# A change to a kernel

A Trainium2 kernel in raw Bass. Each change is traced through the code before it is run; then its result is given, and at the end why.

## The inputs

The reference program's inputs, by name, type and shape:

~~~text
L0_attn_x: float32 [8, 1024, 512]
L0_attn_Wq: float32 [512, 512]
L0_attn_bq: float32 [512]
L0_attn_Wk: float32 [512, 512]
L0_attn_bk: float32 [512]
L0_attn_Wv: float32 [512, 512]
L0_attn_bv: float32 [512]
L0_attn_q_conv: float32 [512, 4]
L0_attn_k_conv: float32 [512, 4]
L0_attn_v_conv: float32 [512, 4]
L0_attn_Wa: float32 [512, 16]
L0_attn_ba: float32 [16]
L0_attn_Wb: float32 [512, 16]
L0_attn_bb: float32 [16]
L0_attn_Wg: float32 [512, 512]
L0_attn_bg: float32 [512]
L0_attn_gn_scale: float32 [512]
L0_attn_gn_bias: float32 [512]
L0_attn_Wo: float32 [512, 512]
L0_attn_bo: float32 [512]
L0_ffn_W_r: float32 [512, 512]
L0_ffn_W_k: float32 [512, 512]
L0_ffn_W_v: float32 [512, 512]
L0_ffn_mu_r: float32 [512]
L0_ffn_mu_k: float32 [512]
~~~

## The kernel

This version passes the check below. Parts that the changes do not touch are left out, as marked.

~~~python
from contextlib import ExitStack
import concourse.bass as bass
from concourse import mybir
F32 = mybir.dt.float32
F32R = mybir.dt.float32r
ALU = mybir.AluOpType
ACT = mybir.ActivationFunctionType
P = 128
C = 512
KT = C // P
B, S = 8, 1024
TOK = 512
NT = B * S // TOK
TPB = S // TOK
H, HD = 16, 32
HG = P // HD
CH = 32
NCH = S // CH
CPT = TOK // CH
# ... lines 20 to 31 left out
    last = None
# ... lines 33 to 37 left out
def build_identity(nc, pool, ident, done):
    nc.gpsimd.memset(ident, 0.0).then_inc(done, 1)
    pool.wait_ge(done, 1)
    nc.gpsimd.affine_select(out=ident, in_=ident, compare_op=ALU.not_equal, fill=1.0, base=0,
                            pattern=[[-1, P]], channel_multiplier=1).then_inc(done, 1)
def ffn_phase(nc, tag, src, dst, w_dram, mu_dram):
    with ExitStack() as ctx:
        def sb(name, shape, dt=F32):
            return ctx.enter_context(nc.sbuf_tensor(f"{tag}_{name}", shape, dt))
        def sem(name):
            return nc.alloc_semaphore(f"{tag}_{name}")
# ... lines 49 to 53 left out
        xc = sb("xc", [P, KT, TOK])
# ... lines 55 to 69 left out
        ident, ones = sb("ident", [P, P]), sb("ones", [P, P])
        var_tok, std_tok, rstd_tok = (sb(n, [P, KT]) for n in ("var_tok", "std_tok", "rstd_tok"))
        rstd_diag = sb("rstd_diag", [P, KT, P])
        ps_mean = ctx.enter_context(nc.psum_tensor(f"{tag}_mean", [P, TOK], F32))
        ps_rstd = ctx.enter_context(nc.psum_tensor(f"{tag}_rstd", [P, TOK], F32))
# ... lines 75 to 80 left out
        squared, halved2, summed2, var_done = sem("squared"), sem("halved2"), sem("summed2"), sem("var_done")
        ident_step, inverted, diagonal, spread = sem("ident_step"), sem("inverted"), sem("diagonal"), sem("spread")
# ... lines 83 to 127 left out
        def _(dve):
# ... lines 129 to 139 left out
            def weight_low(n, half):
                dve.wait_ge(w_high[n], 1)
                ks = slice(2 * half, 2 * half + 2)
# ... lines 143 to 149 left out
            def centre(t):
                dve.wait_ge(mean_done, t + 1)
                nc.vector.tensor_tensor(xc[:], x[:], ps_mean[:].unsqueeze(1).to_broadcast([P, KT, TOK]),
# ... lines 153 to 162 left out
            def deviations(t, ps_var=ps_mean):
# ... lines 164 to 168 left out
                nc.vector.tensor_tensor(rstd_diag[:], ident[:].unsqueeze(1).to_broadcast([P, KT, P]),
                                        rstd_tok[:].unsqueeze(2).to_broadcast([P, KT, P]), ALU.mult).then_inc(diagonal, 1)
            def normalise(t):
# ... lines 172 to 175 left out
                nc.vector.tensor_tensor(xn[:, :, 1:TOK + 1], xc[:], ps_rstd[:].unsqueeze(1).to_broadcast([P, KT, TOK]),
# ... lines 177 to 218 left out
            def first_centre():
                dve.wait_ge(mean_done, 1)
                for k in range(KT):
                    nc.vector.tensor_tensor(xc[:, k, :], x[:, k, :], ps_mean[:], ALU.subtract).then_inc(
                        centred0 if k < KT - 1 else centred, 1)
            def first_squares():
                for j in range(2):
                    if j == 0:
                        dve.wait_ge(squared0, 2)
                    else:
                        dve.wait_ge(squared, 1)
# ... lines 230 to 233 left out
            def first_mix(k):
                last = k == KT - 1
                nc.vector.tensor_tensor(xn[:, k, 1:TOK + 1], xc[:, k, :], ps_rstd[:], ALU.mult).then_inc(
# ... lines 237 to 265 left out
            dve.wait_ge(ident_step, 2)
# ... lines 267 to 286 left out
        def _(pool):
            def squares(t):
                pool.wait_ge(squared, t + 1)
# ... lines 290 to 292 left out
            def slot(t, more):
# ... lines 294 to 297 left out
                for m in range(KT):
# ... lines 299 to 302 left out
                    elif not more:
                        added.then_inc(out_piece, 1)
            build_identity(nc, pool, ident[:], ident_step)
# ... lines 306 to 309 left out
        def _(act):
            def square(t):
                act.wait_ge(centred, t + 1)
                nc.scalar.activation(diff[:], xc[:], ACT.Square).then_inc(squared, 1)
            def deviation(t):
                act.wait_ge(var_copied, t + 1)
                nc.scalar.activation(std_tok[:], var_tok[:], ACT.Sqrt).then_inc(std_ready, 1)
# ... lines 317 to 326 left out
            def activated(t, m):
# ... lines 328 to 332 left out
                nc.scalar.activation(act2[:, m, :], act2[:, m, :], ACT.Square).then_inc(act_sq, 1)
# ... lines 334 to 355 left out
            def first_squares():
                for k in range(KT):
# ... lines 358 to 361 left out
                    nc.scalar.activation(diff[:, k, :], xc[:, k, :], ACT.Square).then_inc(
                        squared0 if k < KT - 1 else squared, 1)
# ... lines 364 to 381 left out
        def _(pe):
# ... lines 383 to 385 left out
            def var(t):
                pe.wait_ge(summed2, t)
                for j in range(KT):
                    last = nc.tensor.matmul(ps_mean[:, j:j + 1], sum2[:, j * P:(j + 1) * P], mean_w[:, 0:1], start=(j == 0),
                                            stop=True, skip_group_check=True)
# ... lines 391 to 395 left out
            def project(t, n, nth, m, done):
# ... lines 397 to 404 left out
                elif m == 2:
# ... lines 406 to 412 left out
            def first_var():
                for i in range(2):
                    pe.wait_ge(squares0, i + 1)
                    for j in range(KT):
                        last = nc.tensor.matmul(ps_rstd[:, j:j + 1], half2[:, i, j * P:(j + 1) * P], mean_w[:, 0:1],
                                                start=(i == 0 and j == 0), stop=True, skip_group_check=True)
# ... lines 419 to 427 left out
                    for m in range(KT):
                        last = product(nc, ring[m][:], *W["r"], m, mix_h["r"], mix_l["r"], tiles=(k,))
                        if k == KT - 1:
                            last.then_inc(r_done, 1)
            def slot(t, more, first=False):
                if first:
                    first_r()
                else:
                    if more:
                        mean(t + 1)
                    for m in range(KT):
                        project(t, "r", 0, m, r_done)
                project(t, "k", 1, 0, k_done)
                if more:
                    var(t + 1)
                project(t, "k", 1, 1, k_done)
                if more:
                    spread_rstd(t + 1)
                for m in range(2, KT):
                    project(t, "k", 1, m, k_done)
                pe.wait_ge(w_split["v"], 2)
                pe.wait_ge(gated, KT * t + KT)
                pe.wait_ge(relued, KT * t + 2)
                for k in range(2):
                    pe.wait_ge(act_low, KT * t + k + 1)
                    for m in range(KT):
                        product(nc, ring[(8 + m) % 6][:], *W["v"], m, act_h, act_l, tiles=(k,))
                pe.wait_ge(act_low, KT * t + KT)
                for m in range(KT):
                    product(nc, ring[(8 + m) % 6][:], *W["v"], m, act_h, act_l, tiles=(2, 3)).then_inc(v_done, 1)
            pe.wait_ge(consts, 1)
            first_mean()
            first_var()
            spread_rstd(0)
            slot(0, True, first=True)
            with pe.Fori(1, NT - 1) as t:
                slot(t, True)
            slot(NT - 1, False)
def attn_in_phase(nc, tag, src, streams, coeffs, last_decay, gate_dram, w_dram, wab_dram, bias_dram, ab_bias_dram, conv_dram):
    with ExitStack() as ctx:
        def sb(name, shape, dt=F32):
            return ctx.enter_context(nc.sbuf_tensor(f"{tag}_{name}", shape, dt))
        def pb(name):
            return ctx.enter_context(nc.psum_tensor(f"{tag}_ps_{name}", [P, TOK], F32))
        def sem(name):
            return nc.alloc_semaphore(f"{tag}_{name}")
        HROWS = slice(2 * H, 4 * H)
        BROWS = slice(4 * H, 6 * H)
        W = {n: (sb(f"w{n}h", [P, KT, C], F32R), sb(f"w{n}l", [P, KT, C], F32R)) for n in "qkvg"}
        wab_h, wab_l = sb("wab_h", [P, KT, P], F32R), sb("wab_l", [P, KT, P], F32R)
        bias = sb("bias", [P, 4, KT])
        ab_bias = sb("ab_bias", [P, 1])
# ... lines 480 to 492 stand in the diff
        var_tok, std_tok, rstd_tok = (sb(n, [P, KT]) for n in ("var_tok", "std_tok", "rstd_tok"))
        rstd_diag = sb("rstd_diag", [P, KT, P])
        padded = [sb(f"padded{r}", [P, TOK + TAPS - 1]) for r in range(3)]
        tail = sb("tail", [P, 3 * KT, TAPS - 1])
        bias_tap = sb("bias_tap", [P, 3 * KT])
# ... lines 498 to 504 stand in the diff
        flat = buf[:].rearrange("p c s g i -> p (c s g i)")
        stage = {n: flat[:, s * KT * C:(s + 1) * KT * C].rearrange("p (k n) -> p k n", k=KT) for s, n in enumerate("qkv")}
        stage["g"] = gate[:]
        wab_in, wab_pad = sb("wab_in", [P, KT, 2 * H]), conv[0][:].rearrange("p (k n) -> p k n", k=KT)
        ps_mean, ps_rstd, ps_rows, ps_ab = pb("mean"), pb("rstd"), pb("rows"), pb("ab")
        ring = [pb(f"ring{n}") for n in range(4)]
        w_loaded = {n: sem(f"w{n}_loaded") for n in "qkvg"}
        w_high, w_split = {n: sem(f"w{n}_high") for n in "qkvg"}, {n: sem(f"w{n}_split") for n in "qkvg"}
        ab_loaded, ab_placed, ab_split, bias_loaded, padded_w = (
            sem("ab_loaded"), sem("ab_placed"), sem("ab_split"), sem("bias_loaded"), sem("padded_w"))
        heads_selected, ready, mask_ready = sem("heads_selected"), sem("ready"), sem("mask_ready")
        x_loaded, gate_stored = sem("x_loaded"), sem("gate_stored")
        stored = [sem(f"stored{n}") for n in "qkv"]
        halved, summed, mean_done, centred = sem("halved"), sem("summed"), sem("mean_done"), sem("centred")
        squared, halved2, summed2, var_done = sem("squared"), sem("halved2"), sem("summed2"), sem("var_done")
        ident_step, inverted, diagonal, spread_done = sem("ident_step"), sem("inverted"), sem("diagonal"), sem("spread_done")
        var_copied, std_ready, norm_step = sem("var_copied"), sem("std_ready"), sem("norm_step")
        x_high, x_low = sem("x_high"), sem("x_low")
        group_done, ab_done, alpha_ready, beta_ready = sem("group_done"), sem("ab_done"), sem("alpha_ready"), sem("beta_ready")
# ... lines 524 to 529 stand in the diff
        gate_ready, ends_ready, taps_ready = sem("gate_ready"), sem("ends_ready"), sem("taps_ready")
        D_STEPS, D_UNITS, P_STEPS, P_UNITS = TAPS + 1, 8, 2 * TAPS, 4
        COEFF_DMAS = 16 * 7
        def dve_unit(u):
            return u // 3 * 2 + u % 3
        def wait_convolved(eng, t, u):
            if u % 3 == 2:
                eng.wait_ge(pool_conv, P_STEPS * (P_UNITS * t + u // 3 + 1))
            else:
                eng.wait_ge(conv_step, D_STEPS * (D_UNITS * t + dve_unit(u) + 1))
        block = ctx.enter_context(nc.Block())
        @block.sync
        def _(sp):
            sp.dma_start(x[:], src[0, :, :, :]).then_inc(x_loaded, 16)
            sp.dma_start(stage["q"], w_dram["q"]).then_inc(w_loaded["q"], 16)
            sp.dma_start(wab_in[:], wab_dram).then_inc(ab_loaded, 16)
            sp.wait_ge(padded_w, 1)
            for n in range(2):
                for r in range(2):
                    rows = slice((2 + 2 * n + r) * H, (3 + 2 * n + r) * H)
                    sp.dma_start(ab_bias[rows, :], ab_bias_dram[n * H:(n + 1) * H, :].rearrange("(g h) o -> h g o", h=HG),
                                 allow_slow_non_contiguous=True).then_inc(ab_loaded, 16)
            for n in "kvg":
                sp.dma_start(stage[n], w_dram[n]).then_inc(w_loaded[n], 16)
            for dst, s in ((bias[:], bias_dram), (taps[:], conv_dram)):
                sp.dma_start(dst, s).then_inc(bias_loaded, 16)
            def load_x(t):
                sp.wait_ge(centred, t)
                sp.dma_start(x[:], src[t, :, :, :]).then_inc(x_loaded, 16)
            def store_stream(t, j):
                sp.dma_start(streams[bass.ds(t * CPT, CPT), :, j * KT * CH:(j + 1) * KT * CH].rearrange("c p f -> p c f"),
                             buf[:, :, j, :, :].rearrange("p c g i -> p c (g i)")).then_inc(stored[j], 16)
            def store_rows(pair, s, k, tile, row):
                sp.dma_start(coeffs[bass.ds(pair, 1), s % 2 * CPT:(s % 2 + 1) * CPT, k, s // 2, :, :].rearrange("a c r i -> r (a c) i"),
                             tile[row:row + H, :].rearrange("r (c i) -> r c i", i=CH)).then_inc(coeff_stored, 16)
            def slot(pair, s, ahead):
                t = pair * 4 + s
                if ahead:
                    load_x(t + 2)
                for j in range(3):
                    sp.wait_ge(silued, 12 * t + 4 * j + 4)
                    store_stream(t, j)
                    if j == 1:
                        sp.wait_ge(ends_ready, t + 1)
                        store_rows(pair, s, K_DECAY, decay, 2 * H)
                        sp.dma_start(last_decay.rearrange("h g n -> (h g) n")[:, bass.ds(t * CPT, CPT)],
                                     gamma_end[2 * H:3 * H, :]).then_inc(coeff_stored, 16)
                sp.wait_ge(gate_ready, KT * t + 2 * KT)
                sp.dma_start(gate_dram[bass.ds(t, 1), :, :, :].rearrange("a p k n -> (a p) k n"), gate[:]).then_inc(gate_stored, 16)
                sp.wait_ge(norm_ready, t + 1)
                store_rows(pair, s, K_QNORM, inv_norm, 2 * H)
                store_rows(pair, s, K_KNORM, inv_norm, 3 * H)
                sp.wait_ge(beta_scaled, t + 1)
                store_rows(pair, s, K_BETA, beta, 3 * H)
                sp.wait_ge(gamma_scaled, t + 1)
                store_rows(pair, s, K_QDECAY, gamma_norm, 2 * H)
                store_rows(pair, s, K_KDECAY, gamma_norm, 3 * H)
            load_x(1)
            with sp.Fori(0, PAIRS - 1) as pair:
                for s in range(4):
                    slot(pair, s, True)
            for s in range(4):
                slot(PAIRS - 1, s, s < 2)
            for j in range(3):
                sp.wait_ge(stored[j], 16 * NT)
            sp.wait_ge(gate_stored, 16 * NT)
            sp.wait_ge(coeff_stored, COEFF_DMAS * NT)
        @block.vector
        def _(dve):
            nc.vector.memset(ab_bias[:], 0.0).then_inc(padded_w, 1)
            nc.vector.memset(mean_w[:], 1.0 / C)
# ... lines 601 to 606 stand in the diff
            dve.wait_ge(mask_ready, 1)
            nc.vector.memset(not_first[:, 0:TOK:CH], 0.0)
            nc.vector.memset(start_mask[:, 0:NT:TPB, :, :], 0.0).then_inc(mask_ready, 1)
            dve.wait_ge(mask_ready, 2)
            def weight_high(n):
                dve.wait_ge(w_loaded[n], 16)
                nc.vector.tensor_copy(W[n][0][:], stage[n]).then_inc(w_high[n], 1)
            def weight_low(n):
# ... lines 615 to 624 stand in the diff
                for n in range(2):
                    for r in range(2):
                        cols = slice((2 + 2 * n + r) * H, (3 + 2 * n + r) * H)
                        last = nc.vector.tensor_copy(wab_pad[:, :, cols].rearrange("p k (h g) -> p k h g", h=HG),
                                                     wab_in[:, :, n * H:(n + 1) * H].rearrange("p k (g h) -> p k h g", h=HG))
                last.then_inc(ab_placed, 1)
                dve.wait_ge(ab_placed, 1)
                nc.vector.tensor_copy(wab_h[:], wab_pad).then_inc(ab_placed, 1)
                dve.wait_ge(ab_placed, 2)
                nc.vector.tensor_tensor(wab_l[:], wab_pad, wab_h[:].bitcast(F32), ALU.subtract).then_inc(ab_split, 1)
            def bias_taps():
                dve.wait_ge(bias_loaded, 32)
                nc.vector.tensor_tensor(bias_tap[:].rearrange("p (j k) -> p j k", k=KT), bias[:, 0:3, :], taps[:, :, :, TAPS - 1],
                                        ALU.mult).then_inc(taps_ready, 1)
            def sums(t):
                dve.wait_ge(x_loaded, 16 * t + 16)
                nc.vector.tensor_tensor(half[:], x[:, 0:2, :], x[:, 2:4, :], ALU.add).then_inc(halved, 1)
                dve.wait_ge(halved, t + 1)
                nc.vector.tensor_tensor(sum1[:], half[:, 0, :], half[:, 1, :], ALU.add).then_inc(summed, 1)
            def centre(t):
                dve.wait_ge(mean_done, t + 1)
                nc.vector.tensor_tensor(xc[:], x[:], ps_mean[:].unsqueeze(1).to_broadcast([P, KT, TOK]),
                                        ALU.subtract).then_inc(centred, 1)
            def deviations(t):
                dve.wait_ge(var_done, t + 1)
                nc.vector.tensor_scalar_add(var_tok[:], ps_mean[:, 0:KT], LN_EPS).then_inc(var_copied, 1)
                dve.wait_ge(std_ready, t + 1)
                nc.vector.reciprocal(rstd_tok[:], std_tok[:]).then_inc(inverted, 1)
                dve.wait_ge(inverted, t + 1)
                nc.vector.tensor_tensor(rstd_diag[:], ident[:].unsqueeze(1).to_broadcast([P, KT, P]),
                                        rstd_tok[:].unsqueeze(2).to_broadcast([P, KT, P]), ALU.mult).then_inc(diagonal, 1)
            def normalise(t):
                dve.wait_ge(spread_done, t + 1)
                nc.vector.tensor_tensor(xc[:], xc[:], ps_rstd[:].unsqueeze(1).to_broadcast([P, KT, TOK]),
                                        ALU.mult).then_inc(norm_step, 1)
            def low(t, s):
                dve.wait_ge(x_high, t + 1)
                nc.vector.tensor_tensor(xl[s][:], xc[:], xh[s][:].bitcast(F32), ALU.subtract).then_inc(x_low, 1)
            def mask_tails(t):
                dve.wait_ge(conv_step, D_STEPS * D_UNITS * t)
                dve.wait_ge(pool_conv, P_STEPS * P_UNITS * t)
                nc.vector.tensor_tensor(tail[:].unsqueeze(1), tail[:].unsqueeze(1), start_mask[:, bass.ds(t, 1), :, :],
                                        ALU.mult).then_inc(tails_masked, 1)
                dve.wait_ge(tails_masked, t + 1)
            def convolve(t, u):
                pad, out = padded[u % 3], conv[u % 3]
                at = D_STEPS * (D_UNITS * t + dve_unit(u))
                dve.wait_ge(biased, 12 * t + u + 1)
                nc.vector.tensor_copy(pad[:, 0:TAPS - 1], tail[:, u, :]).then_inc(conv_step, 1)
                dve.wait_ge(conv_step, at + 1)
                nc.vector.tensor_copy(tail[:, u, :], pad[:, TOK:TOK + TAPS - 1]).then_inc(conv_step, 1)
                for n in range(TAPS - 1):
                    dve.wait_ge(conv_step, at + 2 + n)
                    nc.vector.scalar_tensor_tensor(out=out[:], in0=pad[:, n:n + TOK], scalar=taps[:, u // KT, u % KT, n:n + 1],
                                                   in1=out[:], op0=ALU.mult, op1=ALU.add).then_inc(conv_step, 1)
            def decays(t):
                dve.wait_ge(alpha_ready, t + 1)
                dve.wait_ge(coeff_stored, COEFF_DMAS * t)
                nc.vector.tensor_tensor(decay[HROWS, :], alpha[HROWS, :], not_first[HROWS, :], ALU.mult).then_inc(decay_ready, 1)
                dve.wait_ge(decay_ready, t + 1)
                nc.vector.tensor_tensor(alpha[HROWS, :], alpha[HROWS, :], decay[HROWS, :], ALU.subtract).then_inc(first_ready, 1)
                dve.wait_ge(first_ready, t + 1)
                nc.vector.tensor_tensor_scan(gamma[HROWS, :], decay[HROWS, :], alpha[HROWS, :], 0.0, ALU.mult,
                                             ALU.add).then_inc(scanned, 1)
# ... lines 689 to 696 stand in the diff
                dve.wait_ge(beta_ready, t + 1)
                nc.vector.tensor_tensor(beta[HROWS, :], beta[HROWS, :], inv_norm[HROWS, :], ALU.mult).then_inc(beta_scaled, 1)
                nc.vector.tensor_tensor(gamma_norm[HROWS, :], gamma[HROWS, :], inv_norm[HROWS, :], ALU.mult).then_inc(gamma_scaled, 1)
            def slot(t, s, ahead):
                mask_tails(t)
                if ahead:
                    centre(t + 1)
                for u in (0, 1, 3, 4):
                    convolve(t, u)
                decays(t)
                if ahead == 2:
                    sums(t + 2)
                convolve(t, 6)
                if ahead:
                    deviations(t + 1)
                convolve(t, 7)
                if ahead:
                    normalise(t + 1)
                convolve(t, 9)
                if ahead:
                    low(t + 1, 1 - s)
                convolve(t, 10)
                norms(t)
            sums(0)
            weight_high("q")
            centre(0)
            weight_low("q")
            weight_high("k")
            select_heads()
            dve.wait_ge(ident_step, 2)
            deviations(0)
            weight_low("k")
            normalise(0)
            place_ab()
            low(0, 0)
            sums(1)
            bias_taps()
            with dve.Fori(0, NT // 2 - 1) as r:
                slot(2 * r, 0, 2)
                slot(2 * r + 1, 1, 2)
            slot(NT - 2, 0, 1)
            slot(NT - 1, 1, 0)
        @block.gpsimd
        def _(pool):
            build_identity(nc, pool, ident[:], ident_step)
            def weight_low(n):
                pool.wait_ge(w_high[n], 1)
                nc.gpsimd.tensor_tensor(W[n][1][:], stage[n], W[n][0][:].bitcast(F32), ALU.subtract).then_inc(w_split[n], 1)
            def squares(t):
                pool.wait_ge(squared, t + 1)
                nc.gpsimd.tensor_tensor(half2[:], sq[:, 0:2, :], sq[:, 2:4, :], ALU.add).then_inc(halved2, 1)
                pool.wait_ge(halved2, t + 1)
                nc.gpsimd.tensor_tensor(sum2[:], half2[:, 0, :], half2[:, 1, :], ALU.add).then_inc(summed2, 1)
            def convolve(t, u):
                at = P_STEPS * (P_UNITS * t + u // 3)
                pad, out = padded[2], conv[2]
                def turn():
                    pool.sem_inc(pool_turns, 1)
                pool.wait_ge(biased, 12 * t + u + 1)
                turn()
                nc.gpsimd.tensor_copy(pad[:, 0:TAPS - 1], tail[:, u, :]).then_inc(pool_conv, 1)
                pool.wait_ge(pool_conv, at + 1)
                turn()
                nc.gpsimd.tensor_copy(tail[:, u, :], pad[:, TOK:TOK + TAPS - 1]).then_inc(pool_conv, 1)
                for n in range(TAPS - 1):
                    pool.wait_ge(pool_conv, at + 2 + 2 * n)
                    turn()
                    nc.gpsimd.tensor_scalar(term[:], pad[:, n:n + TOK], taps[:, u // KT, u % KT, n:n + 1], 1.0,
                                            ALU.mult, ALU.mult).then_inc(pool_conv, 1)
                    pool.wait_ge(pool_conv, at + 3 + 2 * n)
                    nc.gpsimd.tensor_tensor(out[:], out[:], term[:], ALU.add).then_inc(pool_conv, 1)
            def slot(t, more):
                pool.wait_ge(tails_masked, t + 1)
                if more:
                    squares(t + 1)
                for u in (2, 5, 8, 11):
                    convolve(t, u)
            squares(0)
            weight_low("v")
            weight_low("g")
            with pool.Fori(0, NT - 1) as t:
                slot(t, True)
            slot(NT - 1, False)
        @block.scalar
# ... lines 781 to 787 stand in the diff
            def high(t, s):
                act.wait_ge(norm_step, t + 1)
                if not isinstance(t, int) or t > 1:
                    act.wait_ge(group_done, 16 * (t - 1))
                nc.scalar.activation(xh[s][:], xc[:], ACT.Copy).then_inc(x_high, 1)
            def shift(t, u):
                act.wait_ge(group_done, 16 * t + u + 1)
                if u >= 3:
                    wait_convolved(act, t, u - 3)
                nc.scalar.activation(padded[u % 3][:, TAPS - 1:], ring[u % 4][:], ACT.Identity,
                                     bias=bias[:, u // KT, u % KT:u % KT + 1])
                if u < 3:
                    act.wait_ge(silued, 12 * t)
                else:
                    act.wait_ge(silued, 12 * t + u - 2)
                nc.scalar.activation(conv[u % 3][:], ring[u % 4][:], ACT.Identity, bias=bias_tap[:, u:u + 1],
                                     scale=taps[:, u // KT, u % KT, TAPS - 1:TAPS]).then_inc(biased, 1)
            def silu(t, u, more):
                j, m = divmod(u, KT)
                wait_convolved(act, t, u)
                if m == 0:
                    act.wait_ge(stored[j], 16 * t)
                    for n in "qkv"[j * 3:]:
                        act.wait_ge(w_split[n], 1)
                view = buf[:, :, j, m, :]
# ... lines 813 to 825 stand in the diff
                    act.wait_ge(heads_summed, 8 * t)
                    square(t + 1)
                for u in range(12):
                    shift(t, u)
                    if u > 1:
                        silu(t, u - 2, more)
                    if u == 4:
                        act.wait_ge(ab_done, t + 1)
                        act.wait_ge(coeff_stored, COEFF_DMAS * t)
                        nc.scalar.activation(alpha[HROWS, :], ps_ab[HROWS, :], ACT.Sigmoid,
                                             bias=ab_bias[HROWS, :]).then_inc(alpha_ready, 1)
                        nc.scalar.activation(beta[HROWS, :], ps_ab[BROWS, :], ACT.Sigmoid,
                                             bias=ab_bias[BROWS, :]).then_inc(beta_ready, 1)
                    if more and u == 7:
                        deviation(t + 1)
# ... lines 841 to 847 stand in the diff
                for m in range(KT):
                    if m == 2:
                        silu(t, 11, more)
                    act.wait_ge(group_done, 16 * t + 12 + m + 1)
                    nc.scalar.activation(gate[:, m, :], ring[m][:], ACT.Silu, bias=bias[:, 3, m:m + 1]).then_inc(gate_ready, 1)
            def weight_high(n):
                act.wait_ge(w_loaded[n], 16)
                nc.scalar.activation(W[n][0][:], stage[n], ACT.Copy).then_inc(w_high[n], 1)
            act.wait_ge(ready, 1)
            act.sem_inc(gate_ready, KT)
            square(0)
            weight_high("v")
            deviation(0)
            weight_high("g")
            high(0, 0)
            act.wait_ge(taps_ready, 1)
            with act.Fori(0, NT // 2 - 1) as r:
                slot(2 * r, 0, True)
                slot(2 * r + 1, 1, True)
            slot(NT - 2, 0, True)
            slot(NT - 1, 1, False)
        @block.tensor
        def _(pe):
            def mean(t):
                pe.wait_ge(summed, t + 1)
                nc.tensor.matmul(ps_mean[:], mean_w[:], sum1[:], start=True, stop=True).then_inc(mean_done, 1)
            def var(t):
                pe.wait_ge(summed2, t + 1)
                for j in range(KT):
                    last = nc.tensor.matmul(ps_mean[:, j:j + 1], sum2[:, j * P:(j + 1) * P], mean_w[:, 0:1], start=(j == 0),
                                            stop=True, skip_group_check=True)
                last.then_inc(var_done, 1)
            def spread_rstd(t):
# ... lines 881 to 892 stand in the diff
                pe.wait_ge(ab_split, 1)
                product(nc, ps_ab[:], wab_h, wab_l, 0, xh[s], xl[s]).then_inc(ab_done, 1)
                for u in range(16):
                    j, m = divmod(u, KT)
                    if m == 0:
                        pe.wait_ge(w_split["qkvg"[j]], 1)
                    if more and u == 1:
                        mean(t + 1)
                    if u < 4:
                        pe.wait_ge(gate_ready, KT * t + u + 1)
                    else:
                        pe.wait_ge(biased, 12 * t + u - 3)
# ... lines 905 to 912 stand in the diff
                        spread_rstd(t + 1)
            pe.wait_ge(ready, 1)
            mean(0)
            var(0)
            spread_rstd(0)
            with pe.Fori(0, NT // 2 - 1) as r:
                slot(2 * r, 0, True)
                slot(2 * r + 1, 1, True)
            slot(NT - 2, 0, True)
            slot(NT - 1, 1, False)
DELTA, IN_BLOCK, OFF_BLOCK = range(3)
BLOCK = 4
PAIRS = B // 2
G = 2 * KT
def recurrence_masks():
    import numpy as np
    j, i = np.arange(P)[:, None] % CH, np.arange(CH)[None, :]
    kinds = [i == j, (i > j) & (i // BLOCK == j // BLOCK), (i > j) & (i // BLOCK != j // BLOCK)]
    return np.stack([np.tile(k, (1, G)) for k in kinds], axis=1).astype(np.float32)
def recurrence_phase(nc, tag, streams, coeffs, last_decay, masks_dram, o_all, parts):
    with ExitStack() as ctx:
        def sb(name, shape, dt=F32):
            return ctx.enter_context(nc.sbuf_tensor(f"{tag}_{name}", shape, dt))
        def pb(name, width):
            t = ctx.enter_context(nc.psum_tensor(f"{tag}_ps_{name}", [P, G * width * CH], F32))
            return t[:].rearrange("p (g w i) -> p g w i", g=G, i=CH)
        def sem(name):
            return nc.alloc_semaphore(f"{tag}_{name}")
        tile = [P, G, CH]
        pair = [P, 2, G, CH]
        flat = "p g i -> p (g i)"
        masks = sb("masks", [P, 3, G * CH])
        early = [sb(f"early{s}", [P, 4, 2, KT, CH]) for s in range(2)]
        k_in = [sb(f"k_in{s}", [P, 2, KT, CH]) for s in range(2)]
        qkv = [sb(f"qkv{s}", [P, 2, 3, KT, CH]) for s in range(2)]
        late = [sb(f"late{s}", [P, 2, 2, KT, CH]) for s in range(2)]
        end_decay = sb("end_decay", [P, KT, B, NCH])
        qk_pe = sb("qk_pe", [P, 2, 2, KT, CH])
        kb = sb("kb", tile)
        dmat, d_norm, kb_t = sb("dmat", tile), sb("d_norm", pair), sb("kb_t", tile)
        d_pair, gqk = sb("d_pair", pair), sb("gqk", pair)
        kwp_next = [sb(f"kwp_next{s}", pair) for s in range(PAIRS)]
        kwp = sb("kwp", pair)
        a_pair, a_in_t, a2_t = sb("a_pair", pair), sb("a_in_t", tile), sb("a2_t", tile)
        tg = sb("tg", pair)
        tf, f_t = sb("tf", pair), sb("f_t", tile)
        yf, f2_t = sb("yf", pair), sb("f2_t", tile)
        f4_t, y2, inv_t = sb("f4_t", tile), sb("y2", tile), sb("inv_t", tile)
        state = sb("state", [P, B, KT, CH])
        state_t, s_decayed = sb("state_t", tile), sb("s_decayed", tile)
        z_t, z, u = sb("z_t", tile), sb("z", tile), sb("u", tile)
        ps_scores, ps_a, ps_tg, ps_f, ps_f2 = pb("scores", 2), pb("a", 2), pb("tg", 2), pb("f", 2), pb("f2", 2)
# ... lines 965 to 984 left out
        EARLY_LOADS, LATE_LOADS = 16 * (HG + 1), 16 * (HG + 1)
# ... lines 986 to 993 left out
        def coeff_rows(h, p, c, first, n):
            rows = coeffs[p, bass.ds(c, 1), first:first + n, :, h * KT:(h + 1) * KT, :]
            return rows.rearrange("a k b g i -> (a k b) (g i)").unsqueeze(0).to_broadcast([HD, 2 * n, KT * CH])
        def load_late(eng, p, c, s):
            for h in range(HG):
                eng.dma_start(late[s][h * HD:(h + 1) * HD].rearrange("p k b g i -> p (k b) (g i)"),
                              coeff_rows(h, p, c, K_QDECAY, 2)).then_inc(late_loaded[s], 16)
            eng.dma_start(qkv[s][:].rearrange("p b s g i -> p b (s g i)"), chunk_rows(p, c)).then_inc(late_loaded[s], 16)
        def load_qk(eng, p, c):
            eng.dma_start(qk_pe[:].rearrange("p b s g i -> p b (s g i)"),
                          chunk_rows(p, c)[:, :, 0:2 * KT * CH]).then_inc(qk_loaded, 16)
        block = ctx.enter_context(nc.Block())
        @block.sync
        def _(sp):
            def load_early(p, c, s):
                for h in range(HG):
                    sp.dma_start(early[s][h * HD:(h + 1) * HD].rearrange("p k b g i -> p (k b) (g i)"),
                                 coeff_rows(h, p, c, K_DECAY, 4)).then_inc(early_loaded[s], 16)
                sp.dma_start(k_in[s][:].rearrange("p b g i -> p b (g i)"),
                             chunk_rows(p, c)[:, :, NK_ * KT * CH:(NK_ + 1) * KT * CH]).then_inc(early_loaded[s], 16)
# ... lines 1014 to 1021 left out
            def slot(p, c):
# ... lines 1023 to 1028 left out
                elif n + 3 == STEPS:
# ... lines 1030 to 1046 left out
        def _(pool):
# ... lines 1048 to 1055 left out
            def scale_more(m, s, s4):
# ... lines 1057 to 1065 left out
                nc.gpsimd.tensor_tensor(d_pair[:], d_norm[:, 1].unsqueeze(1).to_broadcast(pair),
                                        masks[:, IN_BLOCK:OFF_BLOCK + 1, :].rearrange("p w (g i) -> p w g i", i=CH),
# ... lines 1068 to 1071 left out
                nc.gpsimd.tensor_tensor(kwp_next[s4][:, 0], kb_t[:], dmat[:, :, CH - 1:CH].to_broadcast(tile), mul).then_inc(kw_ready, 1)
            def first_inverse(m):
# ... lines 1074 to 1076 left out
                nc.gpsimd.tensor_tensor(tg[:, 0], masks[:, DELTA, :].rearrange("p (g i) -> p g i", i=CH), a_pair[:, 0],
                                        ALU.subtract).then_inc(t2_ready, 1)
            def decay_state(n, p, c):
                pool.wait_ge(state_ready, STATE_0 + n)
                nc.gpsimd.tensor_tensor(s_decayed[:].rearrange("p (b g) i -> p b g i", b=2), state[:, 2 * p:2 * p + 2],
                                        end_decay[:, :, 2 * p:2 * p + 2, bass.ds(c, 1)].rearrange("p g b c -> p b g c")
                                        .to_broadcast([P, 2, KT, CH]), mul).then_inc(sdec_ready, 1)
# ... lines 1084 to 1103 left out
            pool.wait_ge(end_loaded, 16 * HG)
            def slot(p, c):
# ... lines 1106 to 1109 left out
                elif n + 3 == STEPS:
# ... lines 1111 to 1257 left out
        def _(act):
# ... lines 1259 to 1267 left out
            def output(n, p, c):
                act.wait_ge(wrote, n + 1)
                nc.scalar.activation(o_all[:, 2 * p:2 * p + 2, :, bass.ds(c * CH, CH)],
# ... lines 1271 to 1282 left out
            for h in range(HG):
                act.dma_start(end_decay[h * HD:(h + 1) * HD].rearrange("p g b c -> p (g b c)"),
                              last_decay[h].rearrange("g n -> (g n)").unsqueeze(0).to_broadcast([HD, B * NCH * KT])).then_inc(end_loaded, 16)
# ... lines 1286 to 1303 left out
        def _(pe):
            def per_head(out, lhs_t, rhs, done, firsts=(0,)):
                if done is not scores_done:
                    pe.sem_inc(pe_turns, 1)
                for g in range(G):
                    for h in range(HG):
                        rows = slice(h * HD, (h + 1) * HD)
                        last = nc.tensor.matmul(out(rows, g), lhs_t(rows, g), rhs(rows, g), start=g in firsts,
                                                stop=True, skip_group_check=True)
# ... lines 1313 to 1394 left out
def attn_out_phase(nc, tag, o_all, parts, gate_dram, src, dst, wo_dram, vec_dram):
    with ExitStack() as ctx:
        def sb(name, shape, dt=F32):
            return ctx.enter_context(nc.sbuf_tensor(f"{tag}_{name}", shape, dt))
        def sem(name):
            return nc.alloc_semaphore(f"{tag}_{name}")
# ... lines 1401 to 1420 left out
        stat_step, partial_done, head_summed, rooted, scaled = (
            sem("stat_step"), sem("partial_done"), sem("head_summed"), sem("rooted"), sem("scaled"))
# ... lines 1423 to 1457 left out
        def _(dve):
# ... lines 1459 to 1484 left out
            def head_scale(b):
                dve.wait_ge(rooted, b + 1)
# ... lines 1487 to 1521 left out
            for t in range(NT):
                b, s = divmod(t, TPB)
                for m in range(KT):
# ... lines 1525 to 1528 left out
                    elif m < 2 and b + 3 - (s == 0) < B:
# ... lines 1530 to 1538 left out
        def _(pool):
            view = head_mean[:].rearrange("p (h d) -> p h d", h=HG)
            nc.gpsimd.memset(head_mean[:], 1.0 / HD).then_inc(pool_step, 1)
            pool.wait_ge(pool_step, 1)
            nc.gpsimd.affine_select(out=view, in_=view, compare_op=ALU.is_ge, fill=0.0, base=0,
                                    pattern=[[-HD, HG], [0, HD]], channel_multiplier=1).then_inc(pool_step, 1)
            pool.wait_ge(pool_step, 2)
            nc.gpsimd.affine_select(out=view, in_=view, compare_op=ALU.is_ge, fill=0.0, base=HD - 1,
                                    pattern=[[HD, HG], [0, HD]], channel_multiplier=-1).then_inc(pool_step, 1)
# ... lines 1548 to 1557 left out
        def _(act):
            def root(b):
                act.wait_ge(stat_step, 11 * b + 8)
                nc.scalar.activation(std[:], var[:], ACT.Sqrt).then_inc(rooted, 1)
            def norm(t, g):
                b = t // TPB
                act.wait_ge(scaled, b + 1)
                view = o_tile(t)[:, g, :]
                nc.scalar.activation(view, view, ACT.Identity, bias=shift[:, b, g:g + 1], scale=scale[:, b, g:g + 1]).then_inc(normed, 1)
# ... lines 1567 to 1571 left out
            root(0)
# ... lines 1573 to 1577 left out
            root(1)
            for t in range(NT):
# ... lines 1580 to 1585 left out
                if s == 1 and b + 2 < B:
                    root(b + 2)
# ... lines 1588 to 1617 left out
def macaron_block(nc, x, masks, ffn_w, ffn_mu, attn_w, wab, attn_bias, ab_bias, taps, wo, out_vec, out):
# ... lines 1619 to 1621 left out
    streams = nc.dram_tensor("streams", [B * NCH, P, 3 * KT * CH], F32).ap()
    coeffs = nc.dram_tensor("coeffs", [PAIRS, NCH, 6, 2, H, CH], F32).ap()
    last_decay = nc.dram_tensor("last_decay", [HG, KT, B * NCH], F32).ap()
# ... lines 1625 to 1671 left out
~~~

## The check

Each version is built for the chip and then run in the instruction-level simulator with its race detector on. The run must end, and the outputs must be finite and agree with the reference within bounds. A version can fail by a data race, a semaphore race, a deadlock, NaN or inf, wrong values, a read of memory that it has not written, or a refusal by the build. The simulator fills memory that was never written with NaN and refuses most reads of bytes that still belong to an earlier tile.

## Change 1, to the kernel above

~~~diff
--- before.py
+++ after.py
@@ -480,13 +480,13 @@
         taps = sb("taps", [P, 3, KT, TAPS])
         mean_w = sb("mean_w", [P, P])
         start_mask = sb("start_mask", [P, NT, 3 * KT, TAPS - 1])
-        head_sum = sb("head_sum", [P, 2 * KT, P])
+        head_sum, in_rows = sb("head_sum", [P, 2, HD]), sb("in_rows", [P, P])
         not_first = sb("not_first", [P, TOK])
         x = sb("x", [P, KT, TOK])
         xc = sb("xc", [P, KT, TOK])
         xh = [sb(f"xh{s}", [P, KT, TOK], F32R) for s in range(2)]
         xl = [sb(f"xl{s}", [P, KT, TOK], F32R) for s in range(2)]
-        sq = sb("sq", [P, 4, TOK])
+        sq = sb("sq", [P, 5, TOK])
         half, half2 = sb("half", [P, 2, TOK]), sb("half2", [P, 2, TOK])
         sum1, sum2 = sb("sum1", [P, TOK]), sb("sum2", [P, TOK])
         ident, ones = sb("ident", [P, P]), sb("ones", [P, P])
@@ -498,7 +498,8 @@
         term = sb("term", [P, TOK])
         conv = [sb(f"conv{r}", [P, TOK]) for r in range(3)]
         alpha, beta, inv_norm = sb("alpha", [P, TOK]), sb("beta", [P, TOK]), sb("inv_norm", [P, TOK])
-        decay, gamma, gamma_norm = sb("decay", [P, TOK]), sb("gamma", [P, TOK]), sb("gamma_norm", [P, TOK])
+        decay, gamma, root = sb("decay", [P, TOK]), sb("gamma", [P, TOK]), sb("root", [P, TOK])
+        gamma_norm = alpha
         gamma_end = sb("gamma_end", [P, CPT])
         buf = sb("buf", [P, CPT, 3, KT, CH])
         gate = sb("gate", [P, KT, TOK])
@@ -524,6 +525,7 @@
         biased, conv_step, silued = sem("biased"), sem("conv_step"), sem("silued")
         pool_conv, tails_masked, pool_turns = sem("pool_conv"), sem("tails_masked"), sem("pool_turns")
         q_squared, heads_summed, rooted = sem("q_squared"), sem("heads_summed"), sem("rooted")
+        rows_ordered = sem("rows_ordered")
         decay_ready, first_ready, scanned, padded_norm, norm_ready = (
             sem("decay_ready"), sem("first_ready"), sem("scanned"), sem("padded_norm"), sem("norm_ready"))
         gamma_scaled, beta_scaled, coeff_stored = sem("gamma_scaled"), sem("beta_scaled"), sem("coeff_stored")
@@ -601,6 +603,7 @@
             nc.vector.memset(ones[:], 1.0).then_inc(ready, 1)
             nc.vector.memset(tail[:], 0.0)
             nc.vector.memset(head_sum[:], 0.0)
+            nc.vector.memset(in_rows[:], 0.0)
             nc.vector.memset(wab_pad, 0.0)
             nc.vector.memset(not_first[:], 1.0)
             nc.vector.memset(start_mask[:], 1.0).then_inc(mask_ready, 1)
@@ -615,10 +618,13 @@
                 dve.wait_ge(w_high[n], 1)
                 nc.vector.tensor_tensor(W[n][1][:], stage[n], W[n][0][:].bitcast(F32), ALU.subtract).then_inc(w_split[n], 1)
             def select_heads():
-                for n in range(2 * KT):
+                for j in range(2):
                     for h in range(HG):
-                        col = (2 + n // KT) * H + h * KT + n % KT
-                        last = nc.vector.memset(head_sum[h * HD:(h + 1) * HD, n, col:col + 1], 1.0)
+                        nc.vector.memset(head_sum[h * HD:(h + 1) * HD, j, j * HG + h:j * HG + h + 1], 1.0)
+                cols = in_rows[:, 2 * H:4 * H].rearrange("p (j h g) -> p j h g", j=2, h=HG)
+                for m in range(KT):
+                    rows = slice(m * HD, (m + 1) * HD)
+                    last = nc.vector.tensor_copy(cols[rows, :, :, m], ident[rows, m * HD:m * HD + 2 * HG].rearrange("p (j h) -> p j h", j=2))
                 last.then_inc(heads_selected, 1)
             def place_ab():
                 dve.wait_ge(ab_loaded, 16 * 5)
@@ -689,8 +695,8 @@
                 dve.wait_ge(scanned, t + 1)
                 nc.vector.tensor_copy(gamma_end[HROWS, :], gamma[HROWS, CH - 1:TOK:CH]).then_inc(ends_ready, 1)
             def norms(t):
-                dve.wait_ge(rooted, t + 1)
-                nc.vector.tensor_scalar_add(inv_norm[HROWS, :], inv_norm[HROWS, :], 1e-6).then_inc(padded_norm, 1)
+                dve.wait_ge(rows_ordered, t + 1)
+                nc.vector.tensor_scalar_add(inv_norm[HROWS, :], ps_rows[HROWS, :], 1e-6).then_inc(padded_norm, 1)
                 dve.wait_ge(padded_norm, t + 1)
                 nc.vector.reciprocal(inv_norm[HROWS, :], inv_norm[HROWS, :]).then_inc(norm_ready, 1)
                 dve.wait_ge(norm_ready, t + 1)
@@ -781,7 +787,7 @@
         def _(act):
             def square(t):
                 act.wait_ge(centred, t + 1)
-                nc.scalar.activation(sq[:], xc[:], ACT.Square).then_inc(squared, 1)
+                nc.scalar.activation(sq[:, 0:KT, :], xc[:], ACT.Square).then_inc(squared, 1)
             def deviation(t):
                 act.wait_ge(var_copied, t + 1)
                 nc.scalar.activation(std_tok[:], var_tok[:], ACT.Sqrt).then_inc(std_ready, 1)
@@ -813,13 +819,13 @@
                 nc.scalar.activation(view, conv[u % 3][:].rearrange("p (c i) -> p c i", i=CH), ACT.Silu).then_inc(silued, 1)
                 if j < 2:
                     act.wait_ge(silued, 12 * t + u + 1)
-                    if u >= 4:
-                        act.wait_ge(heads_summed, 8 * t + u - 3)
-                    elif more:
+                    if u > 4:
+                        act.wait_ge(heads_summed, 8 * t + 4)
+                    elif u < 4 and more:
                         act.wait_ge(halved2, t + 2)
                     else:
                         act.wait_ge(heads_summed, 8 * t)
-                    nc.scalar.activation(sq[:, u % 4, :].rearrange("p (c i) -> p c i", i=CH), view,
+                    nc.scalar.activation(sq[:, u % 5, :].rearrange("p (c i) -> p c i", i=CH), view,
                                          ACT.Square).then_inc(q_squared, 1)
             def slot(t, s, more):
                 if more:
@@ -841,7 +847,8 @@
                     if more and u == 10:
                         high(t + 1, 1 - s)
                 act.wait_ge(heads_summed, 8 * t + 8)
-                nc.scalar.activation(inv_norm[HROWS, :], ps_rows[HROWS, :], ACT.Sqrt).then_inc(rooted, 1)
+                act.wait_ge(rows_ordered, t)
+                nc.scalar.activation(root[:], ps_rows[:], ACT.Sqrt).then_inc(rooted, 1)
                 silu(t, 10, more)
                 act.wait_ge(gate_stored, 16 * t)
                 act.wait_ge(w_split["g"], 1)
@@ -881,12 +888,16 @@
                 pe.wait_ge(diagonal, t + 1)
                 nc.tensor.matmul(ps_rstd[:], ones[:], rstd_diag[:].rearrange("p j n -> p (j n)"), start=True,
                                  stop=True).then_inc(spread_done, 1)
-            def head_sums(t, n):
-                pe.wait_ge(q_squared, 8 * t + n + 1)
-                if n == 0:
-                    pe.wait_ge(rooted, t)
-                nc.tensor.matmul(ps_rows[:], head_sum[:, n, :], sq[:, n % 4, :], start=(n == 0),
-                                 stop=(n == 7)).then_inc(heads_summed, 1)
+            def head_sums(t, j):
+                if j == 0:
+                    pe.wait_ge(padded_norm, t)
+                for m in range(KT):
+                    pe.wait_ge(q_squared, 8 * t + KT * j + m + 1)
+                    nc.tensor.matmul(ps_rows[m * HD:(m + 1) * HD, :], head_sum[:, j, :], sq[:, (KT * j + m) % 5, :],
+                                     start=(j == 0), stop=(j == 1), skip_group_check=True).then_inc(heads_summed, 1)
+            def order_rows(t):
+                pe.wait_ge(rooted, t + 1)
+                nc.tensor.matmul(ps_rows[:], in_rows[:], root[:], start=True, stop=True).then_inc(rows_ordered, 1)
             def slot(t, s, more):
                 pe.wait_ge(x_low, t + 1)
                 pe.wait_ge(beta_ready, t)
@@ -905,8 +916,10 @@
                     product(nc, ring[u % 4][:], *W["qkvg"[j]], m, xh[s], xl[s]).then_inc(group_done, 1)
                     if u == 5:
                         pe.wait_ge(heads_selected, 1)
-                    if 5 <= u < 13:
-                        head_sums(t, u - 5)
+                    if u in (8, 12):
+                        head_sums(t, u // 4 - 2)
+                    if u == 13:
+                        order_rows(t)
                     if more and u == 7:
                         var(t + 1)
                     if more and u == 11:
~~~

### Trace

1. Hunks in order.
 - Buffers: `head_sum` shrinks to `[P, 2, HD]`, `in_rows` `[P, P]` is new, and `sq` goes from 4 to 5 slots.
 - `root` `[P, TOK]` is new, and `gamma_norm` becomes another name for `alpha`.
 - Semaphore `rows_ordered` is new.
 - DVE setup: a memset of `in_rows` is added.
 - `select_heads`: eight one-column memsets of `head_sum`, then four copies from `ident` into `in_rows`.
 - `norms`: it waits on `rows_ordered` and reads `ps_rows`.
 - `square` writes `sq[:, 0:KT, :]`.
 - `silu` uses slot `u % 5` with new waits.
 - ACT's root reads all of `ps_rows` and writes `root`, after a wait on `rows_ordered`.
 - PE: `head_sums(t, j)` issues four 32-row matmuls, `order_rows` is added, and the calls move to u = 8, 12 and 13.

2. Space. Per partition, `head_sum` goes from 4096 to 256 bytes, `in_rows` adds 512, and `sq` adds 2048. `root` replaces the `gamma_norm` buffer. The net is -1280 bytes, so space closes.

3. Row mapping. `head_sum[h*32:(h+1)*32, j, j*4+h]` is 1, so output row `m*32 + j*4 + h` holds the sum of head h for stream j, group m. The copy puts `ident[rows, m*32 : m*32+8]`, viewed as (j h), into `cols[rows, :, :, m]`. Row m*32+j*4+h therefore has its 1 in column 32 + 16j + 4h + m. The old column was `(2 + n // KT) * H + h * KT + n % KT`, which is the same number. For j=1, h=2, m=3 both give 59. The mapping closes.

4. PSUM bits. Each j=0 matmul has `start=True` on quadrant m of the `ps_rows` bank. The Trainium skill (PSUM) says the clearing covers the bank times the written quadrants, so the four starts do not clear each other. The j=1 matmuls add into the same quadrants: rows 4 to 7 gain the k sums, and rows 0 to 3 gain zeros. Rows 8 to 31 of each quadrant are written as zeros, so `root` is finite in all 128 rows and zero weights multiply no NaN. Closed.

5. `sq` slots. u = 0..7 use slots 0,1,2,3,4,0,1,2, and the PE reads `(KT*j+m) % 5`, the same sequence. u=4 falls to the `else`, `heads_summed >= 8t`, which covers tile t-1's reads of slot 4. u=5 rewrites slot 0 after `8t+4`, when all j=0 matmuls are complete. u<4 with `more` waits `halved2 >= t+2`, the pool's read of the squares. `square(t+1)` itself came after `heads_summed >= 8t`. On the last tile u<4 waits 8t. Closed.

6. Does the later placement of `head_sums` deadlock? ACT at shift 7 runs `silu(5)` and waits `heads_summed >= 8t+4`. The PE reaches u=8 with `biased >= 12t+5`, given by shift 4. It then needs `q_squared >= 8t+4`, given by `silu(3)` after shift 5. Both precede the blocked instruction. The j=1 call at u=12 needs `q_squared >= 8t+8`, given after shift 9, and its product needs `biased >= 12t+9`. At u=13 `order_rows` waits `rooted >= t+1`. ACT reaches the root after shift 11, which needs group 11, already issued. `high(t+1)` at ACT u=10 needs `norm_step`, fed by `spread_rstd(t+1)` at PE u=11, which is before u=13. No cycle.

7. `ps_rows` and `root` reuse. `order_rows` overwrites `ps_rows` after `rooted`, so ACT's read is finished. DVE reads it after `rows_ordered >= t+1`. The next `head_sums(t+1, 0)` waits `padded_norm >= t+1`, incremented by that DVE read. `root` is rewritten after `rows_ordered >= t`, so the previous matmul has read it. For t=0 the thresholds are 0. Closed.

8. Alias of `alpha`. The scan reads `alpha[HROWS]` and increments `scanned`. DVE waits `scanned >= t+1` before `gamma_norm` is written in `norms`. ACT rewrites `alpha` after `coeff_stored >= COEFF_DMAS * t`. The stores per tile are 1 + 1 + 2 + 1 + 2 = 7, matching 16·7, so tile t-1's stores from `gamma_norm` have landed. `inv_norm`, now written by DVE, is covered by the same wait in `decays`. Closed.

9. Initialisation of the new constants. The zero memsets of `head_sum` and `in_rows` precede the `start_mask` memset that increments `mask_ready`. DVE then waits 1 and later `dve.wait_ge(mask_ready, 2)`, well before `select_heads`. The PE waits `heads_selected` at u=5, before u=8 and u=13. The increment is on the last copy of the in-order engine. Overwriting the zeros is therefore ordered.

10. The new read of `ident`. Who writes it? `build_identity(nc, pool, ident[:], ident_step)` on the pool: a memset, then an `affine_select`, each incrementing `ident_step`. The value is complete at 2. Who reads it now? `select_heads`, through `tensor_copy(cols[rows, :, :, m], ident[rows, ...])` on DVE. The DVE order is:
`weight_high("k")`, `select_heads()`, `dve.wait_ge(ident_step, 2)`, `deviations(0)`.
The wait stands after `select_heads()`. Formerly `select_heads` had only memsets and the first DVE reader of `ident` was `deviations(0)`, so the wait sat correctly then.

11. Could another chain order the pool's writes before these copies? DVE's waits before this point are:
 - `mask_ready`, incremented by DVE itself;
 - `x_loaded` 16, from an SP DMA issued with no wait;
 - `halved`, its own;
 - `w_loaded["q"]`, from SP;
 - `mean_done` 1, from the PE, which waits only `ready` (DVE's memset of `ones`) and `summed` (DVE);
 - `w_high["q"]`, its own;
 - `w_loaded["k"]`, from SP, which waited only `padded_w` from DVE.
None passes through the pool. Of the pool's first other increments, `halved2` and `summed2`, the latter is first needed by `var(0)` on the PE, whose `var_done` DVE waits for in `deviations(0)`, after `select_heads`. The Trainium skill's overview says the engines run in parallel and synchronize only through semaphores. The read and the pool's two writes are therefore unordered. Even if the identity happens to be finished in time, no semaphore establishes it.

12. Remaining legality. Copies start at partitions 0, 32, 64 and 96 with shapes [32, 2, 4] on both sides. The 32-row outputs begin at quadrant starts. `norms` takes one PSUM input. ACT reads PSUM and writes SBUF. Nothing there is refused by a stated rule.

13. Weighing. Arithmetic, slot reuse, the alias and progress all close. One fault remains: DVE reads `ident` in `select_heads` ahead of its only wait on `ident_step`. The missing order is present on every schedule and is met during setup, before any tile is finished. The values would probably be right in simulated time, so the race detector should be what stops the version, with a data race on `ident` between the pool's write and the vector copy.

Verdict before the run: it fails with a data race (chance of passing: 4 in 100).

### Result

The version failed with a data race.

~~~text
RaceCondition: Single-core race (core 0)
READ(ain_ident) without proper synchronization with prior op WRITE(ain_ident) which is Pool instruction #118, but this READ is only synchronized with Pool instructions through #116.
Prior Instruction I-2409 :  PL TensorScalarAffineSelect out=[dt.float32@ain_ident_set:[[128, 128], [1, 128]]] in=[R[Pool_val_1065353216_2410], dt.float32@ain_ident_set:[[128, 128], [1, 128]]] base=0 pattern=[[-1, 128]] channel_multiplier=1 compare_op=AluOpType.not_equal fill_value=nan  update:S[ain_ident_step]++1
Current Instruction I-1648 : DVE TensorCopy out=[dt.float32@ain_in_rows_set+32:[[128, 32], [4, 8]]] in=[dt.float32@ain_ident_set:[[128, 32], [1, 8]]] 
~~~

## Trying a fix

Step 10 found this. The message's READ is the first `tensor_copy(cols[rows, :, :, m], ident[rows, ...])` in `select_heads`; Pool #118 is the `affine_select` whose increment brings `ident_step` to 2. The wait for 2 must precede `select_heads()`; both printed DVE readers are then covered.

~~~diff
--- before.py
+++ after.py
@@ -729,6 +729,6 @@
             weight_low("q")
             weight_high("k")
+            dve.wait_ge(ident_step, 2)
             select_heads()
-            dve.wait_ge(ident_step, 2)
             deviations(0)
             weight_low("k")
~~~

With the wait moved, all four copies come after the pool's memset and `affine_select`, and `deviations(0)` stays behind the same wait. The pool runs `build_identity` first and waits there only on its own `ident_step`, so the earlier wait cannot deadlock. No buffer or count changes. The remaining risk is a fault that the early stop hid, in the `ps_rows` rounds, the five `sq` slots or the `alpha` alias; recounted, these close. Chance of passing: 91 in 100.

The patched version passed the check.

The pass confirms the cause and bears out the forecast that no hidden fault followed; the patched version was not run on a chip. The patch cures the fault and keeps the whole change. It orders slightly more than the fault needs: the eight memsets of `head_sum` now also stand behind `ident_step`, though they do not read `ident`. The wait could instead stand inside `select_heads`, between those memsets and the copies.

## Why change 1 failed

The deciding rule is in the Trainium skill's architecture page: engines run in parallel and synchronize only through semaphores. In the passing kernel `select_heads` held only memsets, and the first DVE reader of the identity was `deviations(0)`, behind the wait. A chip is exposed too: nothing stops DVE reading an unfinished identity, which would put wrong selection weights into `in_rows`. How often that timing would occur is not run.

The trace in hindsight. The verdict before the run was right, by the real cause. Step 10 decided it, and step 11 closed every other chain from Pool to DVE. The patched version's pass supports, in the simulator, the column mapping, the five `sq` slots, the `gamma_norm` alias and the absence of a deadlock, all of which stand unchanged in it. Step 13's remark that the values would probably be right in simulated time was not run separately, since the race detector stopped the version.

To carry over. When code gains a read of a buffer built by another engine, find the wait that orders the reading engine after the builder's last write, directly or through a third engine, and check that it stands before the new read, not merely somewhere in the same setup sequence.
